# Moving part of the tail work of the attention loop (the last PV evacuations and the settle step of batch c = 2·NB−2) from ScalarE to VectorE

A Trainium2 kernel in raw Bass, reviewed for correctness before it was run.

## The reference

~~~python
import numpy as np
import jax
import jax.numpy as jnp
def _softmax(x, axis=-1):
    return jax.nn.softmax(x, axis=axis)
def _gelu(x):
    return jax.nn.gelu(x, approximate=True)
def _silu(x):
    return jax.nn.silu(x)
def _sigmoid(x):
    return jax.nn.sigmoid(x)
def _layernorm(x, axis=-1, eps=1e-05):
    m = jnp.mean(x, axis=axis, keepdims=True)
    v = jnp.var(x, axis=axis, keepdims=True)
    return (x - m) / jnp.sqrt(v + eps)
def _scatter_add(tgt, idx, src, axis=0):
    return tgt.at[idx].add(src)
def _segment_sum(src, seg, n):
    return jax.ops.segment_sum(src, seg, n)
kernel_name = 'mk_macaron_d1_jaxref_r4_628b62'
def setup_inputs(seed: int=0):
    np.random.seed(seed)
    _w = jnp.asarray
    def _L0_attn_setup():
        import jax, jax.numpy as jnp
        import numpy as np
        N_HEAD = 16
        EPS = 1e-05
        ROPE_BASE = 10000.0
        key = jax.random.key(seed)
        ks = jax.random.split(key, 6)
        B, T, C = (2, 512, 256)
        s = 0.02
        return {'x': jax.random.normal(ks[0], (B, T, C), dtype=jnp.float32), 'wq': jax.random.normal(ks[1], (C, C), dtype=jnp.float32) * s, 'wk': jax.random.normal(ks[2], (C, C), dtype=jnp.float32) * s, 'wv': jax.random.normal(ks[3], (C, C), dtype=jnp.float32) * s, 'wproj': jax.random.normal(ks[4], (C, C), dtype=jnp.float32) * s, 'g_rms': jnp.ones((C // N_HEAD,), dtype=jnp.float32)}
    _L0_attn_in = _L0_attn_setup()
    def _L0_ffn_setup():
        import jax, jax.numpy as jnp
        import numpy as np
        D_MODEL = 256
        EXPERT_DIM = 1024
        N_EXPERTS = 8
        CAP_FACTOR = 0.5
        key = jax.random.key(seed)
        ks = jax.random.split(key, 7)
        inp = {'input': jax.random.normal(ks[0], (4, 1024, D_MODEL), dtype=jnp.float32), 'w_switch': jax.random.normal(ks[1], (D_MODEL, N_EXPERTS), dtype=jnp.float32) * 0.02, 'b_switch': jnp.zeros((N_EXPERTS,), jnp.float32), 'w1': jax.random.normal(ks[2], (N_EXPERTS, D_MODEL, EXPERT_DIM), dtype=jnp.float32) * 0.02, 'b1': jnp.zeros((N_EXPERTS, EXPERT_DIM), jnp.float32), 'w2': jax.random.normal(ks[3], (N_EXPERTS, EXPERT_DIM, D_MODEL), dtype=jnp.float32) * 0.02, 'b2': jnp.zeros((N_EXPERTS, D_MODEL), jnp.float32)}
        return inp
    _L0_ffn_in = _L0_ffn_setup()
    _d = {'L0_attn_x': _L0_attn_in['x'], 'L0_attn_wq': _L0_attn_in['wq'], 'L0_attn_wk': _L0_attn_in['wk'], 'L0_attn_wv': _L0_attn_in['wv'], 'L0_attn_wproj': _L0_attn_in['wproj'], 'L0_attn_g_rms': _L0_attn_in['g_rms'], 'L0_ffn_w_switch': _L0_ffn_in['w_switch'], 'L0_ffn_b_switch': _L0_ffn_in['b_switch'], 'L0_ffn_w1': _L0_ffn_in['w1'], 'L0_ffn_b1': _L0_ffn_in['b1'], 'L0_ffn_w2': _L0_ffn_in['w2'], 'L0_ffn_b2': _L0_ffn_in['b2']}
    _x0 = _d['L0_attn_x']
    _d['L0_attn_x'] = jax.random.normal(jax.random.fold_in(jax.random.key(seed), 1), (8, 1024, 256), dtype=_x0.dtype)
    del _x0
    return _d
def reference(L0_attn_x, L0_attn_wq, L0_attn_wk, L0_attn_wv, L0_attn_wproj, L0_attn_g_rms, L0_ffn_w_switch, L0_ffn_b_switch, L0_ffn_w1, L0_ffn_b1, L0_ffn_w2, L0_ffn_b2):
    def _L0_attn_ref(x, wq, wk, wv, wproj, g_rms):
        import jax, jax.numpy as jnp
        import numpy as np
        N_HEAD = 16
        EPS = 1e-05
        ROPE_BASE = 10000.0
        B, T, C = x.shape
        H = N_HEAD
        hd = C // H
        q = (x @ wq.T).reshape(B, T, H, hd)
        k = (x @ wk.T).reshape(B, T, H, hd)
        v = (x @ wv.T).reshape(B, T, H, hd)
        def rms(t):
            var = jnp.mean(t * t, axis=-1, keepdims=True) + EPS
            return g_rms * (t * jax.lax.rsqrt(var))
        q, k = (rms(q), rms(k))
        inv_freq = 1.0 / ROPE_BASE ** (jnp.arange(0, hd, 2, dtype=jnp.float32) / hd)
        freqs = jnp.outer(jnp.arange(T, dtype=jnp.float32), inv_freq)
        cos = jnp.cos(freqs).astype(jnp.bfloat16).astype(jnp.float32)[None, :, None, :]
        sin = jnp.sin(freqs).astype(jnp.bfloat16).astype(jnp.float32)[None, :, None, :]
        def rope(u):
            d = hd // 2
            u1, u2 = (u[..., :d], u[..., d:])
            return jnp.concatenate([u1 * cos + u2 * sin, -u1 * sin + u2 * cos], axis=-1)
        q, k = (rope(q), rope(k))
        qh = q.transpose(0, 2, 1, 3)
        kh = k.transpose(0, 2, 1, 3)
        vh = v.transpose(0, 2, 1, 3)
        scale = 1.0 / jnp.sqrt(jnp.float32(hd))
        scores = jnp.einsum('bhtd,bhsd->bhts', qh, kh) * scale + 1.0
        attn = jax.nn.softmax(scores, axis=-1)
        y = jnp.einsum('bhts,bhsd->bhtd', attn, vh)
        y = y.transpose(0, 2, 1, 3).reshape(B, T, C)
        return y @ wproj.T
    def _L0_ffn_ref(input, w_switch, b_switch, w1, b1, w2, b2):
        import jax, jax.numpy as jnp
        import numpy as np
        D_MODEL = 256
        EXPERT_DIM = 1024
        N_EXPERTS = 8
        CAP_FACTOR = 0.5
        B, S, D = input.shape
        T = B * S
        E = b_switch.shape[0]
        capacity = int(CAP_FACTOR * T / E)
        x = input.reshape(T, D)
        logits = x @ w_switch + b_switch
        probs = jax.nn.softmax(logits, axis=-1)
        pmax = probs.max(axis=-1)
        routes = probs.argmax(axis=-1)
        oh = (routes[:, None] == jnp.arange(E)[None, :]).astype(jnp.int32)
        pos = (jnp.cumsum(oh, axis=0) * oh).sum(-1) - 1
        keep = pos < capacity
        slot = jnp.where(keep, routes * capacity + pos, E * capacity)
        buf = jnp.zeros((E * capacity + 1, D), x.dtype).at[slot].set(x)
        buf_e = buf[:E * capacity].reshape(E, capacity, D)
        h = jax.nn.relu(jnp.einsum('ecd,edh->ech', buf_e, w1) + b1[:, None, :])
        y = jnp.einsum('ech,ehd->ecd', h, w2) + b2[:, None, :]
        y_flat = jnp.concatenate([y.reshape(E * capacity, D), jnp.zeros((1, D), x.dtype)], axis=0)
        out = jnp.where(keep[:, None], y_flat[slot], x)
        scale = pmax / jax.lax.stop_gradient(pmax)
        out = out * scale[:, None]
        return out.reshape(B, S, D)
    x = L0_attn_x
    x = x + 0.5 * _L0_ffn_ref(_layernorm(x, axis=-1), L0_ffn_w_switch, L0_ffn_b_switch, L0_ffn_w1, L0_ffn_b1, L0_ffn_w2, L0_ffn_b2)
    x = x + _L0_attn_ref(_layernorm(x, axis=-1), L0_attn_wq, L0_attn_wk, L0_attn_wv, L0_attn_wproj, L0_attn_g_rms)
    x = x + 0.5 * _L0_ffn_ref(_layernorm(x, axis=-1), L0_ffn_w_switch, L0_ffn_b_switch, L0_ffn_w1, L0_ffn_b1, L0_ffn_w2, L0_ffn_b2)
    return x
_drawn_inputs = setup_inputs
def setup_inputs(seed=0):
    import zlib
    import numpy as np
    out = dict(_drawn_inputs(seed))
    spreads = {'L0_attn_g_rms': (1.0, 0.6),
     'L0_ffn_b_switch': (0.0, 0.1),
     'L0_ffn_b1': (0.0, 0.1),
     'L0_ffn_b2': (0.0, 0.1)}
    factors = {'L0_attn_wq': 4.119, 'L0_attn_wk': 4.151, 'L0_attn_wv': 2.873}
    for name, (base, spread) in spreads.items():
        noise = np.random.default_rng([zlib.crc32(name.encode()), seed]).standard_normal(out[name].shape)
        drawn = base * np.exp(spread * noise) if base else spread * noise
        out[name] = jnp.asarray(drawn.astype(out[name].dtype))
    for name, factor in factors.items():
        out[name] = (out[name] * factor).astype(out[name].dtype)
    return out
~~~

## The kernel before

This version passed the check below.

Parts that the change does not touch are left out, as marked.

~~~python
import numpy as np
import concourse.bass as bass
from concourse import mybir
from collections import namedtuple
from contextlib import ExitStack
F32 = mybir.dt.float32
F32R = mybir.dt.float32r
BF16 = mybir.dt.bfloat16
I32 = mybir.dt.int32
ALU = mybir.AluOpType
ACT = mybir.ActivationFunctionType
AX = mybir.AxisListType
D = 256
H = 16
HD = 16
SEQ = 1024
NE = 8
HID = 1024
EPS = 1e-5
PIECE_Q = (0, 0, 1)
PIECE_K = (0, 1, 0)
ROWS_S, ROWS_ST = 49, 51
ROW, SENT = 516, 260
XC, SCC, TKC, MUC, RSC = 256, 512, 513, 514, 515
RELU_DVE = (3, 6)
UNIT = 16
BATCH = 64
LAG = 20
LATE = 2
HEADS, HEADS_ALONE = (1, 3, 0, 2), (0, 1, 2, 3)
RECIP = 21
EARLY = 12
XT_AT = (9, 10, 11, 12)
QK_AT = (16, 18, 20, 22, 24, 26, 28, 30)
ROOT_AT = (24, 32)
VALUES_AT = (52, 54, 56, 57)
PIECES = ((29, 0, 0), (31, 0, 1), (37, 0, 2), (39, 0, 3), (41, 1, 0), (43, 1, 1), (45, 1, 2), (47, 1, 3))
PIECES_0 = ((40, 0, 0), (41, 0, 2), (42, 1, 0), (43, 1, 2), (0, 1, 1), (1, 1, 3), (2, 0, 1), (4, 0, 3))
BEGIN = {1: 4, 2: 55, **{b: BATCH * (b - 1) - EARLY for b in range(3, 8)}}
PROJ_AT = (32, 33, 34, 35, 36, 37, 38, 39)
Way = namedtuple("Way", "stats mean inverse bias normal transposes turned logits logits_out back shift exp softmax "
                        "onehot count counted slots own settle scatter")
FIRST = (
# ... lines 44 to 76 left out
FIRST_END = 242
LEAVE = 43
LATER = Way(stats=[LEAVE - 8 + i for i in range(8)], mean=LEAVE, inverse=LEAVE, bias=LEAVE,
# ... lines 80 to 84 left out
LAST = LEAVE + 35
AGAIN = (1, 48, 30, 2, 22, 6, 9)
AGAIN_AT = {17: 7, 18: 7, 19: 7, 20: 5}
RING = (4, 5, 6)
V_BANK = 7
RING_ALONE = (4, 5, 6, 1, 2, 3)
PRE, POST = 6, 7
# ... lines 92 to 127 left out
def build_program(nc, NB, x_in, wqkv, wproj, gq, wsw, bsw, w1, b1, w2, b2, cst, out):
    T = NB * SEQ
    NT = T // 128
    CAP = T // (2 * NE)
    CT = CAP // 128
    SLOTS = NE * CAP
    NU = NB * 4
    NS = NU * UNIT
    buf_d = [nc.dram_tensor(f"buf{i}", (SLOTS, SENT), F32, kind="Internal").ap() for i in range(2)]
    x2_d = nc.dram_tensor("x2d", (T, D), F32, kind="Internal").ap()
    after_d = [x2_d, out]
    rs_d = [nc.dram_tensor(f"rs{i}", (4, SEQ), F32, kind="Internal").ap() for i in range(2)]
    qs_d = [nc.dram_tensor(f"qs{i}", (2, 2 * D, SEQ), F32, kind="Internal").ap() for i in range(2)]
    ctx = ExitStack()
    with ctx:
        def sb(name, shape, dt=F32):
            return ctx.enter_context(nc.sbuf_tensor(name, shape, dt))
        def sem(name):
            return ctx.enter_context(nc.semaphore(name))
        def sems(name, n):
            return [sem(f"{name}{i}") for i in range(n)]
        QX = sb("QX", [128, 8, ROW])
        XTH = sb("XTH", [128, 2, SEQ], F32R)
# ... lines 151 to 153 left out
        XTP = nc.alloc_sbuf_tensor_at("XTP", [128, 2, SEQ], F32, offset=xt_at)
        XTL = nc.alloc_sbuf_tensor_at("XTL", [128, 2, SEQ], F32R, offset=xt_at)
        LT = sb("LT", [128, 256])
        CST = sb("CST", [128, 256 + NT + 64 + 64 + 128])
        CC = CST[:, 0:128].rearrange("p (t d) -> p t d", t=8)
        SS_ = CST[:, 128:256].rearrange("p (t d) -> p t d", t=8)
        TOK = CST[:, 256:256 + NT]
        o = 256 + NT
        DESC = CST[:, o:o + 64].rearrange("p (t e) -> p t e", e=8)
        ECAP = CST[:, o + 64:o + 128].rearrange("p (t e) -> p t e", e=8)
        IDN = CST[:, o + 128:o + 256]
        TRI = sb("TRI", [128, 128], BF16)
        ONES = sb("ONES", [128, 128], BF16)
        NEGH = sb("NEGH", [128, 32])
        GQ = sb("GQ", [128, 2, 16])
        TA = sb("TA", [128, 8, 2, 16])
        TB = sb("TB", [128, 8, 2, 16])
        WQH = sb("WQH", [128, 2, 768], F32R)
# ... lines 172 to 174 left out
        WQKV = nc.alloc_sbuf_tensor_at("WQKV", [128, 2, 768], F32, offset=wq_at)
        WQL = nc.alloc_sbuf_tensor_at("WQL", [128, 2, 768], F32R, offset=wq_at)
        WP = sb("WP", [128, 2, D])
        WSW = sb("WSW", [128, 2, 32])
        BSW = sb("BSW", [128, NE])
        B1 = sb("B1", [128, NE, 8])
        ST6 = sb("ST6", [128, 3, 8, 6])
        MV = sb("MV", [128, 3, 8, 2])
        VE = sb("VE", [128, 3, 8])
        SM = [sb(f"SM{i}", [128, 11, 64]) for i in range(2)]
        OHB = sb("OHB", [128, 3, 8, 8], BF16)
        CB = sb("CB", [128, 8], BF16)
        CF = sb("CF", [128, 2, 8])
        IDX = sb("IDX", [128, 2, NT], I32)
        NMX = sb("NMX", [128, 2, 32])
        MT = sb("MT", [32, 2, 2, 128], F32R)
        MR = sb("MR", [32, 2, 128])
        RS = sb("RS", [128, 3, 8])
        NB_ = sb("NB", [128, 3, 8])
        AB = sb("AB", [128, 2, 2, 8])
        RQ = sb("RQ", [128, 2, 128])
        RY = sb("RY", [128, 2, 128])
        RT = sb("RT", [128, 2, 128])
        RC = sb("RC", [128, 2, 32])
# ... lines 199 to 213 left out
        QK = put("QK", [128, 3, 512])
        T3 = put("T3", [128, 512])
        SQ = put("SQ", [128, 512])
        qr_at = at[0]
        QR = put("QR", [128, 8, 512])
        PX = put("PX", [128, 8, 256], here=qr_at + 2048)
        HI = put("HI", [128, 2, 512], F32R)
        R1, LO = put2("R1", [128, 2, 512])
        V17 = [put(f"V17{i}", [128, 8, H, 17]) for i in range(2)]
        QF = [put(f"QF{i}", [128, 2048], F32R) for i in range(3)]
        KF = [put(f"KF{i}", [128, 2048], F32R) for i in range(3)]
        PB = [put(f"PB{i}", [128, 2048]) for i in range(3)]
        YU = put("YU", [128, 2, 512])
        YT = put("YT", [128, 2, 1024])
        SB = put("SB", [128, 1024])
# ... lines 229 to 233 left out
        ZW = 4 * SENT
        ZT = put("ZT", [128, ZW])
        TRIF = put("TRIF", [128, 128])
        ONESF = put("ONESF", [128, 128])
        nx_at = at[0]
        HL, HLR = put2("HL", [128, 8, CAP])
        HHR = put("HHR", [128, 8, CAP], F32R)
        BL, BLR = put2("BL", [128, 2, CAP])
        BHR = put("BHR", [128, 2, CAP], F32R)
        BUF = [put(f"BUF{i}", [128, CT, SENT]) for i in range(3)]
        XB = put("XB", [128, CT, D])
        YO = [put(f"YO{i}", [128, CT, D]) for i in range(2)]
        B2 = put("B2", [128, NE, D])
        SIX = put("SIX", [128, NE, CT], I32)
# ... lines 248 to 251 left out
        PS = ctx.enter_context(nc.psum_tensor("PS", [128, 8, 512], F32))
# ... lines 253 to 308 left out
        def sync_program(e):
# ... lines 310 to 324 left out
            def experts(ph):
                for i in range(8):
                    e.wait_ge(scat[i], 16 * NB * (ph + 1))
                if ph:
                    e.wait_ge(pv_out, 2 * NU)
                    e.wait_ge(pj_full, 8 * NB)
                for x in range(3):
                    load_buf(NE * ph + x)
                e.dma_start(B2[:, :, :], b2.partition_broadcast(128)).then_inc(ld_b2, 16)
                for x in range(NE):
                    X = NE * ph + x
# ... lines 336 to 342 left out
            def store_x(c):
                e.wait_ge(settled, 8 * c + 8)
                e.dma_start(rows(after_d[c // NB], c % NB), batch_x(c)[:, :, 0:D]).then_inc(st_x[c] if c < NB else st_o[c % 4], 16)
            def load_px(b):
# ... lines 347 to 349 left out
            def stores(b, first=0, count=8):
                for k, at, hf, j, m in pieces(b, first, count):
# ... lines 352 to 356 left out
                    for pc, src in enumerate((HI, LO)):
                        e.dma_start(qs_d[b % 2][pc, j * 128:(j + 1) * 128, hf * 512:(hf + 1) * 512],
                                    src[:, k % 2, :].bitcast(F32)).then_inc(st_q[k % 2], 16)
            def load_unit(u):
                b, hq = divmod(u, 4)
# ... lines 362 to 383 left out
            def gather(u):
                b, hq = divmod(u, 4)
                q, half = divmod(u, 2)
                e.wait_ge(pv_out, 2 * u + 2)
                if hq == 0 and b:
                    e.wait_ge(pj_full, 8 * b)
                if u >= 2:
                    e.wait_ge(st_rc[u % 2], 16 * (u // 2))
                for h in range(4):
                    e.dma_start(RC[32 * h:32 * h + 32, u % 2, :],
                                YU[32 * h + 16:32 * h + 17, :, :].rearrange("q t (i x) -> q (t i) x", x=32)
                                ).then_inc(ld_rc, 16)
                for h in range(4):
                    row = 64 * half + 16 * h
                    e.dma_start(YT[row:row + 16, hq // 2, :].rearrange("p (t n) -> p t n", t=2),
                                YU[32 * h:32 * h + 16, :, :]).then_inc(ld_y, 16)
            def spread(u):
                q, half = divmod(u, 2)
# ... lines 402 to 510 left out
        def tensor_program(e):
# ... lines 512 to 574 left out
            def experts(ph):
# ... lines 576 to 590 left out
                for x in range(NE):
                    X = NE * ph + x
# ... lines 593 to 707 left out
            def weigh(j):
                u, r = divmod(j, UNIT)
                th, sbk = divmod(r, 8)
                b, hq = divmod(u, 4)
                if r == 0 and hq == 0:
                    e.wait_ge(v_out, 4 * (b + 1))
                if sbk == 0 and j:
                    e.wait_ge(pv_out, 2 * u + th)
                e.wait_ge(e_out, 4 * j + 4)
                for h in range(4):
                    m = e.matmul(PS[32 * h:32 * h + 17, V_BANK, :], V17[b % 2][:, sbk, hq * 4 + h, :],
                                 PB[j % 3][:, h * 512:(h + 1) * 512], start=(sbk == 0), stop=(sbk == 7))
                m.then_inc(pv_full, 1)
            def again(times, bank=0):
                for i in range(times):
                    e.matmul(PS[:, bank, :], ONES[:, :], ONES[:, :].unsqueeze(1).to_broadcast([128, 4, 128]),
                             start=True, stop=True)
            def between():
                yield LAG + LATE
                e.wait_ge(pv_out, 2 * NU)
                again(AGAIN[1])
                yield PROJ_AT[7] + 1
# ... lines 730 to 750 left out
            for n in range(BATCH):
                side.run(n)
            for n in range(NS + LAST):
                b, r = divmod(n, BATCH)
                if n == 0:
                    side.begin(n, split(0, 4, 4))
# ... lines 757 to 760 left out
                if r == 0 and b >= 1:
                    side.begin(n, post(b - 1))
                    side.begin(n, turned(NB + b - 1))
                    side.begin(n, route(NB + b - 1))
                if n == NS:
                    side.begin(n, between())
                if n % UNIT == 0 and n < NS:
                    side.begin(n, maxima(n // UNIT))
                j = n - LAG
                on = 0 <= j < NS
                for half in range(2):
                    if n < NS:
                        score(n, 0, half)
                    if on:
                        weight(j, half)
                if 0 <= j - LATE < NS:
                    weigh(j - LATE)
                for half in range(2):
                    if on:
                        weight(j, 2 + half)
                    if n < NS:
                        score(n, 1, half)
                if n in AGAIN_AT:
                    again(AGAIN_AT[n], V_BANK)
                if n == NS:
                    e.wait_ge(s_max, 32 * NU)
                    banks[:] = RING_ALONE
                    ringed[0] = 3
                if n >= NS and j - LATE < NS:
                    again(AGAIN[0])
                side.run(n)
            e.wait_ge(s_max, 32 * NU)
            e.wait_ge(e_out, 64 * NU)
            e.wait_ge(pv_out, 2 * NU)
            experts(1)
        def scalar_program(e):
            def normalized(xx, dev, k, rs, n, xn, when, count=8):
                src, dst = xx
                for i in range(count):
                    yield when[i // 2]
                    if i == 0:
                        e.wait_ge(rs, n + 1)
                    e.activation(dst(i), src(i), ACT.Identity, scale=dev(i), bias=NB_[:, k, i:i + 1]
                                 ).then_inc(xn, 1)
            def routed_x(c):
                xx, k, k3 = batch_x(c), c % 2 if c < NB else 1, c % 3 if c < NB else 1
                way = way_of(c, NB)
                src, dst = lambda i: xx[:, i, XC:XC + D], lambda i: xx[:, i, 0:D]
                dev = (lambda i: xx[:, i, RSC:RSC + 1]) if c < NB else lambda i: RS[:, k3, i:i + 1]
                if c < NB or c == 2 * NB - 1:
                    yield from normalized((src, dst), dev, k3, ln_rs, c, ln_xn, way.normal, 8 if c else 4)
                for i in range(8):
                    yield way.settle[i // 2]
                    if i == 0:
                        e.wait_ge(rt_ab, c + 1)
                    e.activation(dst(i), src(i), ACT.Identity, scale=AB[:, k, 0, i:i + 1], bias=AB[:, k, 1, i:i + 1]
                                 ).then_inc(settled, 1)
            def turned(c):
                way = way_of(c, NB)
                for g in range(4):
                    yield way.turned[g]
                    e.wait_ge(xtq_full, 4 * c + g + 1)
                    if 2 <= c < NB and g == 0:
                        e.wait_ge(lg_full, c - 1)
                    e.copy(xtq(c, g), PS[:, xtq_bank(c, g), :].rearrange("p (a n) -> p a n", a=2)).then_inc(xtq_out, 1)
            def route(c):
                way = way_of(c, NB)
                k = c % (3 if c < NB else 2)
                yield way.logits_out
                e.wait_ge(lg_full, c + 1)
                if c:
                    e.wait_ge(lt_full, c)
                e.copy(LT[:, :], PS[:, lg_bank(c), 0:256]).then_inc(lg_out, 1)
# ... lines 834 to 839 left out
            def split_w1(X):
# ... lines 841 to 844 left out
                for n in range(4):
                    c, h = divmod(n, 2)
                    e.copy(W1H[:, c, h * 512:h * 512 + 512], W1[k][:, c, h * 512:h * 512 + 512]).then_inc(w1_hi, 1)
            def split_w2(X):
# ... lines 849 to 854 left out
            def experts(ph):
# ... lines 856 to 866 left out
                for x in range(NE):
                    X = NE * ph + x
# ... lines 869 to 881 left out
            def pre_x(b):
                if b == 0:
                    yield from normalized([lambda i: PX[:, i, :]] * 2, lambda i: RS[:, 0, i:i + 1], 0, pn_rs, b, pn_xn, [6 + i for i in range(4)])
                for g in range(4):
                    yield XT_AT[g]
                    e.wait_ge(xt_full, 4 * b + g + 1)
                    src = PS[:, place["xt", 4 * b + g], :].rearrange("p (a n) -> p a n", a=2)
                    e.copy(XTH[:, :, g * 256:(g + 1) * 256], src)
                    e.copy(XTP[:, :, g * 256:(g + 1) * 256], src).then_inc(xt_raw, 1)
                for t in range(8):
                    yield QK_AT[t]
# ... lines 893 to 910 left out
            def values(b, g):
                yield values_at(b, g)
                e.wait_ge(v_full, 4 * b + g + 1)
                if g == 0:
                    e.wait_ge(set_up, 2)
                    if b >= 2:
                        e.wait_ge(pv_full, 64 * (b - 1))
                e.copy(V17[b % 2][:, 2 * g:2 * g + 2, :, 0:16],
                       PS[:, place["v", 4 * b + g], :].rearrange("p (t h d) -> p t h d", t=2, h=H)).then_inc(v_out, 1)
# ... lines 920 to 933 left out
            def exponential(j, i):
                h, tile = heads(j)[i], 4 * j + i
                e.wait_ge(e_full, tile + 1)
                if j >= 3 and i == 0:
                    e.wait_ge(pv_full, j - 2)
                e.activation(PB[j % 3][:, h * 512:(h + 1) * 512], PS[:, place["e", tile], :], ACT.Exp
                             ).then_inc(e_out, 1)
            def weighed(j):
                u, r = divmod(j, UNIT)
                th, sbk = divmod(r, 8)
                if sbk == 7:
                    e.wait_ge(pv_full, j + 1)
                    if u:
                        e.wait_ge(ld_y, 64 * u)
                        e.wait_ge(ld_rc, 64 * u)
                    e.copy(YU[:, th, :], PS[:, V_BANK, :]).then_inc(pv_out, 1)
            e.wait_ge(set_z, 1)
            e.activation(LT[:, 0:1], ZT[:, 0:1], ACT.Exp)
# ... lines 952 to 984 left out
                side.run(n)
            for n in range(NS + LAST):
                b, r = divmod(n, BATCH)
                if n == 0:
                    side.begin(n, split(0, 4, 4))
                    prepare(side, BEGIN[1], 1, pre_x, split, values)
                for k in range(2, NB):
                    if n == BEGIN[k]:
                        prepare(side, n, k, pre_x, split, values)
                if r == 0 and b >= 1:
                    side.begin(n, post(b - 1))
                    side.begin(n, routed_x(NB + b - 1))
                    side.begin(n, turned(NB + b - 1))
                    side.begin(n, route(NB + b - 1))
                if n % UNIT == 0 and n < NS:
                    side.begin(n, maxima(n // UNIT))
                j = n - LAG
                on = 0 <= j < NS
                if on:
                    for i in range(3):
                        exponential(j, i)
                if 0 <= j - LATE < NS:
                    weighed(j - LATE)
                if on:
                    exponential(j, 3)
                side.run(n)
                if n == NS + LAG + LATE:
                    e.wait_ge(pv_full, 16 * NU)
                    split_w1(NE)
                    split_w2(NE)
            for k in range(4):
                e.wait_ge(st_o[k], 16 * NB // 4)
            for i in range(8):
                e.wait_ge(scat[i], 32 * NB)
            experts(1)
        def vector_program(e):
            own = own_v
            def moments(k, src, at_stats, at_mean, here, ve, mean=None):
                for i in range(8):
                    yield at_stats[i]
                    here(i)
                    m = e.bn_stats(ST6[:, k, i, :], src(i))
                own.out(m)
                yield at_mean
# ... lines 1029 to 1033 left out
                if mean is not None:
                    e.tensor_copy(mean, MV[:, k, :, 0])
                e.tensor_scalar(VE[:, k, :], MV[:, k, :, 1], EPS, None, ALU.add).then_inc(ve, 1)
            def route(c):
                ph, b = divmod(c, NB)
                k = c % (3 if c < NB else 2)
                xx, way = batch_x(c), way_of(c, NB)
                def here(i):
                    if c < NB:
# ... lines 1043 to 1046 left out
                    elif i % 2 == 0:
                        e.wait_ge(res_out, 4 * b + i // 2 + 1)
                src = lambda i: xx[:, i, XC:XC + D]
                yield from moments(c % 3 if c < NB else 1, src, way.stats, way.mean, here, ln_ve, xx[:, :, MUC])
                if c < NB:
                    k3 = c % 3
                    yield way.bias
                    e.wait_ge(ln_dev, c + 1)
                    e.scalar_tensor_tensor(NB_[:, k3, :], MV[:, k3, :, 0], -1.0, xx[:, :, RSC], ALU.mult, ALU.mult
                                           ).then_inc(ln_rs, 1)
                    if c == 0:
                        for i in range(4, 8):
                            e.tensor_scalar(xx[:, i, 0:D], src(i), MV[:, k3, i, 0:1], xx[:, i, RSC:RSC + 1],
                                            ALU.subtract, ALU.mult).then_inc(ln_x0, 1)
                v = lambda j: SM[k][:, j, :].rearrange("p (t e) -> p t e", e=8)
# ... lines 1062 to 1067 left out
                e.tensor_tensor(
                    v(0).rearrange("p (g j) e -> p j g e", j=2),
                    PS[:, lt_bank(c), 0:256].rearrange("p (j g x) -> p j g x", j=2, g=4)[:, :, :, 0:NE],
                    BSW[:, :].unsqueeze(1).unsqueeze(1).to_broadcast([128, 2, 4, 8]), ALU.add).then_inc(lt_out, 1)
                e.wait_ge(lt_out, c + 1)
                own.out(e.tensor_reduce(s8(0), v(0), AX.X, ALU.max))
# ... lines 1074 to 1076 left out
                e.wait_ge(rt_exp, c + 1)
                own.out(e.tensor_reduce(s8(1), v(2), AX.X, ALU.add))
                own.wait(e)
                own.out(e.reciprocal(s8(2), s8(1)))
# ... lines 1081 to 1087 left out
                own.wait(e)
                e.scalar_tensor_tensor(xx[:, :, SCC], s8(3), 0.5, s8(4), ALU.mult, ALU.mult).then_inc(rt_sc, 1)
                e.tensor_scalar(xx[:, :, TKC], TOK[:, b * 8:b * 8 + 8], -1.0, float(SLOTS + T), ALU.mult, ALU.add)
                yield way.onehot
                own.out(e.tensor_tensor(v(4), v(3), bc(s8(3)), ALU.is_equal))
# ... lines 1093 to 1102 left out
                e.tensor_copy(OHB[:, k, :, :], v(6)).then_inc(rt_oh, 1)
                own.out(e.tensor_reduce(CF[:, 1, :], v(6).rearrange("p t e -> p e t"), AX.X, ALU.add))
                yield way.slots
                own.wait(e)
                if b:
                    own.out(e.tensor_tensor(CF[:, 0, :], CF[:, 0, :], CF[:, 1, :], ALU.add))
                else:
                    own.out(e.tensor_copy(CF[:, 0, :], CF[:, 1, :]))
# ... lines 1111 to 1113 left out
                e.wait_ge(cum_out, c + 1)
                yield later(way.slots, 1)
                e.tensor_tensor(v(7), v(5), v(6), ALU.mult)
                own.out(e.tensor_tensor(v(8), v(5), ECAP, ALU.add))
                own.wait(e)
                e.tensor_reduce(s8(6), v(7), AX.X, ALU.add)
                yield later(way.slots, 2)
                own.out(e.tensor_tensor(v(0), v(8), v(6), ALU.mult))
                own.wait(e)
                own.out(e.tensor_reduce(s8(7), v(0), AX.X, ALU.add))
                own.wait(e)
                e.tensor_scalar(t8(0), s8(6), float(CAP), None, ALU.is_ge)
                yield later(way.slots, 2)
                own.out(e.tensor_tensor(t8(1), TOK[:, b * 8:b * 8 + 8], s8(7), ALU.subtract))
                own.wait(e)
                own.out(e.tensor_tensor(t8(2), t8(1), t8(0), ALU.mult))
                yield later(way.slots, 3)
                own.wait(e)
                own.out(e.tensor_tensor(t8(3), t8(2), s8(7), ALU.add))
                own.wait(e)
                e.tensor_copy(IDX[:, ph, b * 8:b * 8 + 8], t8(3)).then_inc(rt_idx, 1)
                if c < NB:
                    yield way.own
                    if c >= 2:
                        e.wait_ge(settled, 8 * (c - 1))
                    e.wait_ge(rt_sc, c + 1)
                    e.wait_ge(ln_rs, c + 1)
                    own.out(e.tensor_tensor(AB[:, c % 2, 0, :], xx[:, :, SCC], xx[:, :, RSC], ALU.mult))
                    own.out(e.tensor_tensor(AB[:, c % 2, 1, :], xx[:, :, SCC], NB_[:, k3, :], ALU.mult))
                    own.wait(e)
                    e.tensor_scalar(AB[:, c % 2, 0, :], AB[:, c % 2, 0, :], 1.0, None, ALU.add).then_inc(rt_ab, 1)
            def split_w1(X):
                k = X % 2
                for n in range(4):
                    c, h = divmod(n, 2)
                    part = slice(h * 512, h * 512 + 512)
                    e.wait_ge(w1_hi, 4 * X + n + 1)
                    e.tensor_tensor(W1L[k][:, c, part], W1[k][:, c, part], W1H[:, c, part].bitcast(F32), ALU.subtract
                                    ).then_inc(w1_lo, 1)
            def split_w2(X):
                k = X % 2
                for n in range(4):
                    part = slice(2 * n, 2 * n + 2)
# ... lines 1157 to 1159 left out
            def experts(ph):
# ... lines 1161 to 1171 left out
                for x in range(NE):
                    X = NE * ph + x
                    k, q = x % 2, x % 3
                    for c8 in range(8):
                        if c8 in RELU_DVE:
                            e.wait_ge(l1_full, 8 * X + c8 + 1)
                            e.tensor_scalar(HL[:, c8, :], PS[:, c8 % 2, 0:CAP], B1[:, x, c8:c8 + 1], 0.0,
                                            ALU.add, ALU.max).then_inc(h_dve, 1)
                        e.wait_ge(h_hi, 8 * X + c8 + 1)
                        e.tensor_tensor(HLR[:, c8, :], HL[:, c8, :], HHR[:, c8, :].bitcast(F32), ALU.subtract
# ... lines 1182 to 1186 left out
                    e.wait_ge(ld_buf[q], 16 * ((3, 3, 2)[q] * ph + x // 3 + 1))
                    own.out(e.tensor_scalar(SIX[:, x, :], BUF[q][:, :, TKC - XC], -1.0, float(T), ALU.mult, ALU.add))
                    if x == 0:
                        e.wait_ge(ld_b2, 16 * (ph + 1))
                    if X >= 2:
                        e.wait_ge(st_y[k], 64 * (X // 2))
                    for s in range(CT):
                        e.wait_ge(l2_full, 4 * X + s + 1)
                        e.tensor_tensor(YO[k][:, s, :], PS[:, 2 + s, 0:D], B2[:, x, :], ALU.add).then_inc(yo_sum, 1)
                    for s in range(CT):
                        e.wait_ge(yo_sum, 4 * X + s + 1)
                        e.scalar_tensor_tensor(YO[k][:, s, :], YO[k][:, s, :], BUF[q][:, s, SCC - XC:SCC - XC + 1],
                                               BUF[q][:, s, 0:D], ALU.mult, ALU.add).then_inc(yo_done, 1)
            def pre_x(b):
                def here(i):
# ... lines 1202 to 1204 left out
                for t in range(8):
                    n = 8 * b + t
                    hf, kk = divmod(t, 4)
                    yield QK_AT[t] + 1
                    e.wait_ge(qk_sq, n + 1)
                    if kk == 0 and b:
                        e.wait_ge(rq_root, 2 * b + hf - 1)
                    e.tensor_reduce(RQ[:, hf, 32 * kk:32 * kk + 32], SQ[:, :].rearrange("p (g d) -> p g d", d=16),
                                    AX.X, ALU.add).then_inc(sq_sum, 1)
                    if b == 0:
                        turn(e, own, n, t)
# ... lines 1216 to 1218 left out
                    for hf in range(2):
                        e.wait_ge(rq_root, hf + 1)
                        for i in range(4):
                            scale(e, 4 * hf + i)
            def split(b, first=0, count=8):
                for k, at, hf, j, m in pieces(b, first, count):
                    if k < 4 and b == 0:
                        yield at + 1
                        e.wait_ge(sp_raw, 8 * b + k + 1)
                        e.tensor_tensor(LO[:, k % 2, :], R1[:, k % 2, :], HI[:, k % 2, :].bitcast(F32), ALU.subtract
                                        ).then_inc(sp_lo[hf], 1)
            def maxima(u):
                p = u % 2
                yield UNIT + 1
                e.wait_ge(mt_hi, u + 1)
                e.tensor_tensor(MT[:, p, 1, :], MR[:, p, :], MT[:, p, 0, :].bitcast(F32), ALU.subtract
                                ).then_inc(mt_out, 1)
            def sums(u):
                yield LAG + LATE + RECIP
                e.wait_ge(ld_rc, 64 * (u + 1))
                e.reciprocal(RC[:, u % 2, :], RC[:, u % 2, :]).then_inc(y_rec, 1)
            def maximum(n, i):
                u, r = divmod(n, UNIT)
                tile = 2 * n + i
                e.wait_ge(s_full, tile + 1)
                at = 16 * i + r
                e.tensor_reduce(NMX[:, u % 2, at:at + 1], PS[:, 2 * i:2 * i + 2, :], AX.XY, ALU.max, negate=True
                                ).then_inc(s_max, 1)
            e.memset(ZT[:, :], 0.0).then_inc(set_z, 1)
            own.out(e.memset(NEGH[:, :], -0.5))
            side = Side()
            for n in range(FIRST_END):
                if n == 0:
                    for c in range(NB):
                        side.begin(0, route(c))
                side.run(n)
                if n == FIRST[0].mean:
                    e.wait_ge(ld_tri, 32)
                    e.tensor_copy(TRI[:, :], TRIF[:, :])
                    e.tensor_copy(ONES[:, :], ONESF[:, :]).then_inc(set_up, 1)
                    e.wait_ge(ld_cst, 16)
                    e.wait_ge(ld_par, 32)
                if n == FIRST_END - 1:
# ... lines 1262 to 1279 left out
            own.out(e.memset(V17[1][:, :, :, 16:17], 1.0))
            e.memset(PS[:, V_BANK, :], 0.0).then_inc(set_up, 1)
            prepare(side, 0, 0, pre_x, split)
            for n in range(BATCH):
                side.run(n)
            for n in range(NS + LAST):
                b, r = divmod(n, BATCH)
                if n == 0:
                    side.begin(n, split(0, 4, 4))
                    prepare(side, BEGIN[1], 1, pre_x, split)
                for k in range(2, NB):
                    if n == BEGIN[k]:
                        prepare(side, n, k, pre_x, split)
                if r == 0 and b >= 1:
                    side.begin(n, route(NB + b - 1))
                if n % UNIT == 0 and n < NS:
                    side.begin(n, maxima(n // UNIT))
                    side.begin(n, sums(n // UNIT))
                if n < NS:
                    maximum(n, 0)
                side.run(n)
                if n < NS:
                    maximum(n, 1)
                if n == NS + LAG + LATE:
                    split_w1(NE)
                    split_w2(NE)
            for k in range(4):
                e.wait_ge(st_o[k], 16 * NB // 4)
            for i in range(8):
                e.wait_ge(scat[i], 32 * NB)
            experts(1)
        g32 = lambda a: a.rearrange("p (g d) -> p g d", d=16)
        def turn(e, own, n, t):
            v4 = lambda a: a.rearrange("p (w h d) -> p w h d", w=2, h=H)
            tb = lambda tab: tab[:, t, :, :].unsqueeze(2).to_broadcast([128, 2, H, 16])
            qk, qr = v4(QK[:, n % 3, :]), QR[:, t, :]
            e.wait_ge(qk_out, n + 1)
            if t >= 4:
                e.wait_ge(xt_full, 4 * (n // 8) + 4)
            if n >= 8:
                e.wait_ge(sp_full, 8 * (n // 8) - (4 if t < 4 and n >= 16 else 0))
            if own.n:
                own.wait(e)
            e.tensor_tensor(v4(qr), qk, tb(TA), ALU.mult)
            e.tensor_tensor(v4(T3[:, :])[:, :, :, 0:8], qk[:, :, :, 8:16], tb(TB)[:, :, :, 0:8], ALU.mult)
            e.tensor_tensor(v4(T3[:, :])[:, :, :, 8:16], qk[:, :, :, 0:8], tb(TB)[:, :, :, 8:16], ALU.mult
                            ).then_inc(rope_free, 1)
            e.wait_ge(rope_free, n + 1)
            own.out(e.tensor_tensor(qr, qr, T3[:, :], ALU.add))
        def scale(e, n):
            t = n % 8
            hf, kk = divmod(t, 4)
            e.tensor_tensor(g32(QR[:, t, :]), g32(QR[:, t, :]),
                            RY[:, hf, 32 * kk:32 * kk + 32].unsqueeze(2).to_broadcast([128, 32, 16]), ALU.mult
                            ).then_inc(rope_out[hf], 1)
        def gpsimd_program(e):
# ... lines 1336 to 1345 left out
            def scatter(c):
                ph, b = divmod(c, NB)
                xx, way = batch_x(c), way_of(c, NB)
                yield way.scatter[0]
                e.wait_ge(rt_idx, c + 1)
                if b == 0:
                    e.wait_ge(zeroed[ph], 16 * zw)
                for i in range(8):
# ... lines 1354 to 1356 left out
                    e.indirect_dma_start(
                        out=buf_d[ph], out_offset=bass.IndirectOffsetOnAxis(ap=IDX[:, ph, b * 8 + i:b * 8 + i + 1], axis=0),
                        in_=xx[:, i, XC:ROW], in_offset=None, bounds_check=SLOTS - 1, oob_is_err=False
                        ).then_inc(scat[i], 16)
            def experts(ph):
# ... lines 1362 to 1372 left out
                for x in range(NE):
                    X = NE * ph + x
# ... lines 1375 to 1383 left out
            def root(m):
                v, y, t = (a[:, m % 2, :] for a in (RQ, RY, RT))
                e.wait_ge(sq_sum, 4 * m + 4)
                own.out(e.tensor_scalar(v, v, 1.0 / HD, EPS, ALU.mult, ALU.add))
                own.wait(e)
                own.out(e.tensor_scalar(y.bitcast(I32), v.bitcast(I32), -0.5, float(0x5F3759DF), ALU.mult, ALU.add))
                own.wait(e)
                for i in range(3):
# ... lines 1392 to 1394 left out
                    own.wait(e)
                    own.out(e.tensor_scalar(t, t, -0.5, 1.5, ALU.mult, ALU.add))
                    own.wait(e)
                    m_ = e.tensor_tensor(y, y, t, ALU.mult)
# ... lines 1399 to 1401 left out
                m_.then_inc(rq_root, 1)
            def normalized(src, dst, k, xn):
                for i in range(8):
                    e.tensor_scalar(dst(i), src(i), RS[:, k, i:i + 1], NB_[:, k, i:i + 1], ALU.mult, ALU.add
                                    ).then_inc(xn, 1)
            def pre_x(b):
# ... lines 1408 to 1441 left out
            def post(b):
                for g in range(4):
# ... lines 1444 to 1446 left out
                    e.tensor_tensor(QX[:, 2 * g:2 * g + 2, XC:XC + D], QX[:, 2 * g:2 * g + 2, 0:D],
                                    QX[:, 2 * g:2 * g + 2, XC:XC + D], ALU.add).then_inc(res_out, 1)
            def sums(u):
                q, half = divmod(u, 2)
                if half:
                    yield LAG + LATE + RECIP + 4
                    e.wait_ge(ld_sb, 64 * (u + 1))
                    e.wait_ge(ld_y, 64 * (u + 1))
                    for th in range(2):
                        part = slice(th * 512, th * 512 + 512)
                        e.tensor_tensor(YT[:, q % 2, part], YT[:, q % 2, part], SB[:, part], ALU.mult).then_inc(y_mul, 1)
            def route(c):
# ... lines 1459 to 1461 left out
                if c < NB:
                    e.wait_ge(ln_ve, c + 1)
                    e.tensor_tensor(xx[:, :, RSC], VE[:, k3, :], NEGH[:, 0:8], ALU.pow).then_inc(ln_dev, 1)
                    yield from scatter(c)
                    return
# ... lines 1467 to 1474 left out
                own.wait(e)
                e.tensor_scalar(AB[:, k, 0, :], AB[:, k, 0, :], 1.0, None, ALU.add).then_inc(rt_ab, 1)
                yield from scatter(c)
            e.memset(WSW[:, :, NE:32], 0.0).then_inc(set_w, 1)
# ... lines 1479 to 1511 left out
def shape_constants(NB):
    T = NB * SEQ
    NT = T // 128
# ... lines 1515 to 1526 left out
    desc = np.tile(8 - e, (128, 8))
    ecap = np.tile(e * cap, (128, 8))
# ... lines 1529 to 1547 left out
def kernel(**inputs):
# ... lines 1549 to 1554 left out
    aps = [nc.dram_tensor(k, v.shape, F32, kind="ExternalInput").ap() for k, v in arrays.items()]
    out = nc.dram_tensor("out_x", (shape[0] * SEQ, D), F32, kind="ExternalOutput").ap()
# ... lines 1557 to 1560 left out
~~~

## The change

In the last iterations of the attention loop, VectorE has run out of score maxima while ScalarE still has exponentials to compute. The change hands VectorE the copies of the last PV accumulations from PSUM to `YU` for every iteration with n ≥ NS. It also hands VectorE the settle step (x·scale + bias) of the second-to-last routed batch. The semaphores `pv_out` and `settled` keep their counts, so the consumers on TensorE and SyncE need no change.

~~~diff
--- before.py
+++ after.py
@@ -808,9 +808,9 @@
                 src, dst = lambda i: xx[:, i, XC:XC + D], lambda i: xx[:, i, 0:D]
                 dev = (lambda i: xx[:, i, RSC:RSC + 1]) if c < NB else lambda i: RS[:, k3, i:i + 1]
                 if c < NB or c == 2 * NB - 1:
                     yield from normalized((src, dst), dev, k3, ln_rs, c, ln_xn, way.normal, 8 if c else 4)
-                for i in range(8):
+                for i in range(8 if c != 2 * NB - 2 else 0):
                     yield way.settle[i // 2]
                     if i == 0:
                         e.wait_ge(rt_ab, c + 1)
                     e.activation(dst(i), src(i), ACT.Identity, scale=AB[:, k, 0, i:i + 1], bias=AB[:, k, 1, i:i + 1]
@@ -1002,9 +1002,9 @@
                 on = 0 <= j < NS
                 if on:
                     for i in range(3):
                         exponential(j, i)
-                if 0 <= j - LATE < NS:
+                if n < NS and 0 <= j - LATE:
                     weighed(j - LATE)
                 if on:
                     exponential(j, 3)
                 side.run(n)
@@ -1131,8 +1131,15 @@
                 own.wait(e)
                 own.out(e.tensor_tensor(t8(3), t8(2), s8(7), ALU.add))
                 own.wait(e)
                 e.tensor_copy(IDX[:, ph, b * 8:b * 8 + 8], t8(3)).then_inc(rt_idx, 1)
+                if c == 2 * NB - 2:
+                    for i in range(8):
+                        yield way.settle[i // 2]
+                        if i == 0:
+                            e.wait_ge(rt_ab, c + 1)
+                        e.tensor_scalar(xx[:, i, 0:D], src(i), AB[:, c % 2, 0, i:i + 1], AB[:, c % 2, 1, i:i + 1],
+                                        ALU.mult, ALU.add).then_inc(settled, 1)
                 if c < NB:
                     yield way.own
                     if c >= 2:
                         e.wait_ge(settled, 8 * (c - 1))
@@ -1236,8 +1243,16 @@
             def sums(u):
                 yield LAG + LATE + RECIP
                 e.wait_ge(ld_rc, 64 * (u + 1))
                 e.reciprocal(RC[:, u % 2, :], RC[:, u % 2, :]).then_inc(y_rec, 1)
+            def weighed(j):
+                u, r = divmod(j, UNIT)
+                th, sbk = divmod(r, 8)
+                if sbk == 7:
+                    e.wait_ge(pv_full, j + 1)
+                    e.wait_ge(ld_y, 64 * u)
+                    e.wait_ge(ld_rc, 64 * u)
+                    e.tensor_copy(YU[:, th, :], PS[:, V_BANK, :]).then_inc(pv_out, 1)
             def maximum(n, i):
                 u, r = divmod(n, UNIT)
                 tile = 2 * n + i
                 e.wait_ge(s_full, tile + 1)
@@ -1299,8 +1314,10 @@
                     maximum(n, 0)
                 side.run(n)
                 if n < NS:
                     maximum(n, 1)
+                elif n - LAG - LATE < NS:
+                    weighed(n - LAG - LATE)
                 if n == NS + LAG + LATE:
                     split_w1(NE)
                     split_w2(NE)
             for k in range(4):
~~~

## The check

The check is the build for the chip, then a run in the instruction-level simulator with its race detector on. The run must end, and the outputs must be finite and agree with the reference within bounds. The ways it can end:

A. it passes
B. a data race: two accesses to the same memory (SBUF, PSUM or DRAM) that nothing orders, a PSUM bank conflict among them
C. a semaphore race: a wait that different increments can meet, or an increment or clear that is not ordered with a wait and can change what the wait sees
D. deadlock or hang: instructions wait on each other for ever, whether the build finds the cycle, the simulator stops, or the run times out
E. NaN or inf turns up in an output or on the way
F. wrong values: finite, but they differ from the reference by more than the check allows
G. a read of memory that was never written or still holds another tile's data, or an access out of bounds
H. the build refuses the kernel: no space, an operand or instruction that the hardware rules do not allow, or a check of the builder such as low-precision accumulation
I. the chip stops the program with an error

## The review, before the run

Sizes: NB = 8, so NU = 32 and NS = 512. The settle step that moved is c = 14.

**PV evacuation, counts.** ScalarE keeps `weighed(j)` for n < 512, so j = 0..489. VectorE takes n = 512..533, so j = 490..511. Only `sbk == 7` acts, so three copies move: j = 495, 503 and 511. ScalarE brings `pv_out` to 61 (its last copy is j = 487) and VectorE brings it to 64. That matches `wait_ge(pv_out, 2 * NU)`.

**Two engines incrementing `pv_out`.** VectorE's first increment follows `pv_full` ≥ 496. TensorE gets there only after `weigh(488)` has waited for `pv_out` ≥ 61. ScalarE's increments are therefore ordered before VectorE's. Safe.

**`YU` and `V_BANK`.** The VectorE copy waits for `pv_full`, `ld_y` ≥ 64u and `ld_rc` ≥ 64u, the waits the ScalarE copy used. TensorE waits for `pv_out` before it overwrites the bank. Dropping `if u:` is harmless because u is 30 or 31. A PSUM to SBUF fp32 copy is legal on VectorE.

**Deadlock.**
- `weighed(495)` runs at VectorE n = 517, and TensorE first needs it at n = 518.
- `sums(30)` on VectorE runs at n = 523, after the copy of n = 517 that its gather needs.
- `sums(31)` runs at n = 539, after the last copy at n = 533.
- GpSimd `sums(31)` runs at n = 543.
- `between()` waits at n = 534.

The order within an iteration also agrees: TensorE runs `weigh` and then its side work, VectorE its side work and then `weighed`. The exact offsets in `LATER` are not shown, so a small risk remains.

**`settled`.** ScalarE reaches 112 for c = 13, VectorE brings it to 120 and ScalarE brings it to 128. `store_x(c)` waits for 8c + 8. The batches from NB on appear to share `QX` (the hidden `batch_x` is assumed), so their reuse goes through the store and keeps increments of neighbouring batches ordered.

**`xx` columns.** `src(i)` is ordered through `res_out`. The overwritten columns 0:D held the normalized rows. Their transposes are finished, because the same VectorE route has already consumed the logits. The scatter reads from `XC` onwards, which is disjoint.

**Operands.** Two fp32 [128, 1] pointer scalars share a dtype, and every operand starts at partition 0. Legal.

**Which half of `AB` (least trusted).** The removed ScalarE path sets `k` by `c % 2 if c < NB else 1`. For c = 14 it therefore read `AB[:, 1, 0, i]` and `AB[:, 1, 1, i]`. That version passed, so GpSimd must fill half 1 for every second-phase batch before it increments `rt_ab`. The diff leaves GpSimd untouched.

The new code reads `AB[:, c % 2, 0, i:i + 1]` and `AB[:, c % 2, 1, i:i + 1]`. Since 14 % 2 = 0, it reads half 0. VectorE's own route last wrote half 0 for c = 6, the same batch in the first FFN phase.

The wait `rt_ab` ≥ 15 does not help, because it guards the other half. It does order the old first-phase write before this read, so there is no race. The bytes were written and are finite, so there is no NaN and no uninitialised read.

**Size of the error.** The scale is 1 + 0.5·rstd.
- In phase 0 the input is close to unit normal, so the stale scale is about 1.5.
- Capacity is 512 per expert, 4096 of 8192 tokens, filled in token order. Most of batch 6 is therefore dropped, and its rows leave phase 0 near 1.5·x.
- In phase 1 rstd is then roughly 0.65 and the right scale is about 1.33.

Most rows of batch 6 come out some 12% too large, with a stale bias as well. These rows go to `out` through `store_x(14)`, and the experts overwrite only kept tokens. An error of this size, in about an eighth of the output, should exceed any reasonable bound.

Chances: A 3%, B 3%, C 1%, D 4%, E 0.5%, F 87%, G 0.5%, H 0.5%, I 0.5%.

Forecast: F.

## The result

The version gave wrong values.

~~~text
output 0 (8, 1024, 256): relative error 5.338e-02 (under 2e-2 is asked for); farthest at (6, 598, 64): -9.846046447753906 for -8.719108581542969
~~~

## The repair

A later version passed the same check. Against the failing version:

~~~diff
--- before.py
+++ after.py
@@ -1131,19 +1131,19 @@
                 own.wait(e)
                 own.out(e.tensor_tensor(t8(3), t8(2), s8(7), ALU.add))
                 own.wait(e)
                 e.tensor_copy(IDX[:, ph, b * 8:b * 8 + 8], t8(3)).then_inc(rt_idx, 1)
                 if c == 2 * NB - 2:
                     for i in range(8):
                         yield way.settle[i // 2]
                         if i == 0:
                             e.wait_ge(rt_ab, c + 1)
-                        e.tensor_scalar(xx[:, i, 0:D], src(i), AB[:, c % 2, 0, i:i + 1], AB[:, c % 2, 1, i:i + 1],
+                        e.tensor_scalar(xx[:, i, 0:D], src(i), AB[:, 1, 0, i:i + 1], AB[:, 1, 1, i:i + 1],
                                         ALU.mult, ALU.add).then_inc(settled, 1)
                 if c < NB:
                     yield way.own
                     if c >= 2:
                         e.wait_ge(settled, 8 * (c - 1))
                     e.wait_ge(rt_sc, c + 1)
                     e.wait_ge(ln_rs, c + 1)
                     own.out(e.tensor_tensor(AB[:, c % 2, 0, :], xx[:, :, SCC], xx[:, :, RSC], ALU.mult))
                     own.out(e.tensor_tensor(AB[:, c % 2, 1, :], xx[:, :, SCC], NB_[:, k3, :], ALU.mult))
~~~

## Why

The fault lies in the index of `AB` in the settle step that was added to VectorE's `route(c)`: `e.tensor_scalar(xx[:, i, 0:D], src(i), AB[:, c % 2, 0, i:i + 1], AB[:, c % 2, 1, i:i + 1],`. The step runs only for `c == 2 * NB - 2`. With NB = 8 that is c = 14, so `c % 2` is 0.

The ScalarE code it replaces chose the half by `c % 2 if c < NB else 1`. For c = 14 it read half 1. The version before the change passed, so half 1 is where the second phase's scale and bias stand. The write itself is on GpSimd, in `AB[:, k, 0, :]`, with `k` set in omitted lines. The two rules agree while c < NB and for odd c, and part at even c from NB on.

The last write to half 0 in the printed code is VectorE's own block under `if c < NB:`, which uses `AB[:, c % 2, ...]`. Its last trip with an even c is c = 6. That is the same batch, b = 6, in the first feed-forward phase. The new step therefore applies first-phase scale and bias to second-phase rows.

The wait `e.wait_ge(rt_ab, c + 1)` guards the right event, but for the other half. The stale half is finite and was written long before, so nothing is raced or uninitialised. The run ends and only the comparison objects.

The message fits:

- The farthest element is (6, 598, 64), and index 6 is the batch of c = 14.
- The two printed values have the ratio 9.846 / 8.719 ≈ 1.129.
- The scale is 1 + 0.5·rstd (`SCC` is 0.5 times a ratio that the reference makes 1). First-phase input is close to unit normal, so the stale scale is about 1.5.
- A row dropped in the first phase leaves it at about 1.5 times its input, so its second-phase rstd is near 0.66 and the right scale near 1.33. The ratio is then about 1.13, with the bias and the attention term neglected.

The repair changes that one line, to `AB[:, 1, 0, i:i + 1], AB[:, 1, 1, i:i + 1]`. The step then reads the half that ScalarE's rule names, and the `rt_ab` wait covers it. This cures the cause, because the bounds and the work are unchanged.

Everything else in the change stays in the repaired version, which passed: `weighed` on VectorE, the split condition `if n < NS and 0 <= j - LATE` on ScalarE, and the skipped loop in `routed_x`. The sharing of `pv_out` and `settled` between two engines thus has nothing to do with the failure.

The evidence does not settle how the tool forms 5.338e-02, nor the exact stale scale and bias at the farthest element. The scales above are estimates. That the error is confined to batch 6 follows from the code; the message names only one element.

## On a chip

It would do the same harm on a chip: the read is ordered and legal but goes to the wrong half of `AB`, so batch 6 would come out wrong with no error. This rests on the code alone; no chip run is shown.

## The review in hindsight

The review was right, in cause and letter. The deciding step was to compare the index rule of the removed path with that of the new one: "The removed ScalarE path sets `k` by `c % 2 if c < NB else 1`", against 14 % 2 = 0. It then used the fact that the earlier version passed to infer that GpSimd fills half 1, although the line that sets GpSimd's `k` is omitted. The repair confirms this with the literal 1.

It also traced half 0 to its last writer, c = 6. That ruled out a race, NaN and an uninitialised read, and left wrong values. Its estimate of "some 12% too large" agrees with the printed ratio of 1.129. Its clearance of the moved `weighed` copies is borne out, since they are unchanged in the passing version.

## What to carry to other kernels

When work moves from one engine's program to another, compare each buffer index in the new code with the one it replaces, at the actual trip number, and find who last wrote the half it names. A rule such as `c % 2` may hold in one phase and not in the next. A wait on the right semaphore does not help if the read goes to the other half: stale finite data that was written and ordered draws no complaint from the race detector or the NaN fill, and here it was the comparison with the reference that showed it.
